# A change to a kernel

A Trainium2 kernel in Tile for eight cores. Each change is traced through the code before it is run; then its result is given, and at the end why.

## The inputs

From the reference program:

~~~python
kernel_name = 'mk_recurrent_d1_jaxref_r4_ee0288'
~~~

The reference program's inputs, by name, type and shape, before any split over the cores:

~~~text
L0_attn_x: bfloat16 [16, 512, 256]
L0_attn_norm_w: bfloat16 [256]
L0_attn_norm_b: bfloat16 [256]
L0_attn_in_proj_w: bfloat16 [1288, 256]
L0_attn_conv_w: bfloat16 [768, 4]
L0_attn_conv_b: bfloat16 [768]
L0_attn_dt_bias: bfloat16 [8]
L0_attn_A_log: bfloat16 [8]
L0_attn_D: bfloat16 [8]
L0_attn_rms_w: bfloat16 [512]
L0_attn_out_proj_w: bfloat16 [256, 512]
L0_ffn_tile_sigs: bfloat16 [8, 256]
L0_ffn_W: bfloat16 [8, 256, 256]
L0_ffn_b: bfloat16 [8, 256]
~~~

## The kernel

This version passes the check below.

~~~python
import contextlib
from concourse import mybir
import concourse.bass as bass
from concourse.libnrt import PhysicalAddress, get_dma_mask_from_physical, logical_to_physical_core_id
F32 = mybir.dt.float32
BF = mybir.dt.bfloat16
I32 = mybir.dt.int32
U32 = mybir.dt.uint32
AF = mybir.ActivationFunctionType
OP = mybir.AluOpType
AX = mybir.AxisListType
ET = mybir.EngineType
EPS = 1e-5
NT = 15
PIECES = ((0, 2), (2, 4), (4, 6), (6, 7), (7, 8))
def input_shard_spec():
    return {"L0_attn_x": (("core_a", "core_b", "hbm"), None, None)}
def kernel(tc, ins, outs):
    nc = tc.nc
    x, out = ins["L0_attn_x"], outs[0]
    V, S, G, P, Y = nc.vector, nc.scalar, nc.gpsimd, nc.tensor, nc.sync
    with contextlib.ExitStack() as es:
        cpool = es.enter_context(tc.sbuf_pool(name="consts", bufs=1))
        wk = es.enter_context(tc.sbuf_pool(name="work", bufs=2))
        pp = es.enter_context(tc.psum_pool(name="ps", bufs=1))
        dr = es.enter_context(tc.tile_pool(name="dr", bufs=1, space=bass.MemoryType.DRAM))
        man = es.enter_context(contextlib.ExitStack())
        man.enter_context(tc.manual_schedule(engines={ET.PE, ET.Activation, ET.Pool}))
        def C(shape, dt, name):
            return cpool.tile(shape, dt, name=name)
        NB = {"mm": 3, "la": 2, "st": 2, "o": 1}
        def PS(tag):
            return pp.tile([128, 512], F32, name=tag, tag=tag, bufs=NB[tag])
        X = C([128, 8, 256], BF, "X")
        vn = C([4, 128], BF, "vn")
        vr = C([10, 128], BF, "vr")
        cwn = C([6, 512], BF, "cwn")
        Wdn = C([8, 256], BF, "Wdn")
        Wn = C([128, 10, 256], BF, "Wn")
        Won = C([128, 2, 512], BF, "Won")
        fW = C([128, 16, 256], BF, "fW")
        fb = C([1, 8, 256], BF, "fb")
        h8 = C([128, 3, 8], BF, "h8")
        sg = C([8, 256], BF, "sg")
        ipw = ins["L0_attn_in_proj_w"]
        def rows_of(name):
            return ins[name][:].rearrange("(a p) -> a p", p=128)
        Y.dma_start(out=X[:, 0:4, :], in_=x[0, :, :].rearrange("(t p) d -> p t d", p=128))
        Y.dma_start(out=vn[0:2, :], in_=rows_of("L0_attn_norm_w"))
        Y.dma_start(out=vn[2:4, :], in_=rows_of("L0_attn_norm_b"))
        Y.dma_start(out=X[:, 4:8, :], in_=x[1, :, :].rearrange("(t p) d -> p t d", p=128))
        S.dma_start(out=Wn[:, 4:10, :], in_=ipw[512:1280, :].rearrange("(t p) d -> p t d", p=128))
        S.dma_start(out=h8[:, 1, :], in_=ins["L0_attn_A_log"][:].partition_broadcast(128))
        Y.dma_start(out=cwn[:], in_=ins["L0_attn_conv_w"][:, :].rearrange("(a p) k -> a (p k)", p=128))
        Y.dma_start(out=vr[0:6, :], in_=rows_of("L0_attn_conv_b"))
        Y.dma_start(out=vr[6:10, :], in_=rows_of("L0_attn_rms_w"))
        Y.dma_start(out=Wn[:, 0:4, :], in_=ipw[0:512, :].rearrange("(t p) d -> p t d", p=128))
        Y.dma_start(out=Won[:], in_=ins["L0_attn_out_proj_w"][:, :].rearrange("(t p) c -> p t c", p=128))
        Y.dma_start(out=fW[:], in_=ins["L0_ffn_W"][:, :, :].rearrange("e (k p) n -> p (e k) n", p=128))
        Y.dma_start(out=fb[:], in_=ins["L0_ffn_b"][:, :].rearrange("(o e) n -> o e n", o=1))
        idb = C([128, 128], BF, "idb")
        G.memset(idb[:], 1.0)
        G.affine_select(out=idb[:], in_=idb[:], compare_op=OP.is_equal, fill=0.0, base=0, pattern=[[-1, 128]], channel_multiplier=1)
        G.dma_start(out=Wdn[:], in_=ipw[1280:1288, :])
        G.dma_start(out=sg[:], in_=ins["L0_ffn_tile_sigs"][:, :])
        G.dma_start(out=h8[:, 0, :], in_=ins["L0_attn_dt_bias"][:].partition_broadcast(128))
        G.dma_start(out=h8[:, 2, :], in_=ins["L0_attn_D"][:].partition_broadcast(128))
        onf = C([128, 128], F32, "onf")
        G.memset(onf[:], 1.0)
        onb = C([128, 128], BF, "onb")
        G.memset(onb[:], 1.0)
        zero = C([128, 256], BF, "zero")
        G.memset(zero[:], 0.0)
        U = C([128, 128], F32, "U")
        G.affine_select(out=U[:], in_=onf[:], compare_op=OP.is_ge, fill=0.0, base=0, pattern=[[1, 128]], channel_multiplier=-1)
        SL = C([128, 128], F32, "SL")
        G.affine_select(out=SL[:], in_=onf[:], compare_op=OP.is_gt, fill=0.0, base=0, pattern=[[-1, 128]], channel_multiplier=1)
        SLb = C([128, 128], BF, "SLb")
        G.affine_select(out=SLb[:], in_=onb[:], compare_op=OP.is_gt, fill=0.0, base=0, pattern=[[-1, 128]], channel_multiplier=1)
        SUb = C([128, 128], BF, "SUb")
        G.affine_select(out=SUb[:], in_=onb[:], compare_op=OP.is_gt, fill=0.0, base=0, pattern=[[1, 128]], channel_multiplier=-1)
        PRE = C([128, 12, 516], BF, "PRE")
        G.memset(PRE[:, :, 0:3], 0.0)
        thr = C([128, 8, 8], F32, "thr")
        G.iota(thr[:], pattern=[[0, 8], [128, 8]], base=0, channel_multiplier=0, allow_small_or_imprecise_dtypes=True)
        before = C([128, 8, 8], F32, "before")
        G.memset(before[:], 128.0)
        G.affine_select(out=before[:], in_=before[:], compare_op=OP.is_gt, fill=0.0, base=0, pattern=[[1, 8], [-1, 8]], channel_multiplier=0)
        slot = C([128, NT, 8], F32, "slot")
        G.iota(slot[:], pattern=[[128, NT], [0, 8]], base=0, channel_multiplier=0, allow_small_or_imprecise_dtypes=True)
        tie = C([128, 64], F32, "tie")
        G.iota(tie[:].rearrange("p (t e) -> p t e", e=8), pattern=[[0, 8], [-1, 8]], base=8, channel_multiplier=0, allow_small_or_imprecise_dtypes=True)
        eps = C([128, 1], F32, "eps")
        G.memset(eps[:], EPS)
        U8 = C([128, 128, 8], BF, "U8")
        G.affine_select(out=U8[:], in_=onb[:, 0:1].unsqueeze(2).to_broadcast([128, 128, 8]), compare_op=OP.is_ge, fill=0.0, base=0, pattern=[[1, 128], [0, 8]], channel_multiplier=-1)
        wl = C([128, 3, 64], F32, "wl")
        G.memset(wl[:], 0.0)
        onr = C([128, 1], BF, "onr")
        G.memset(onr[:], 1.0 / 512)
        eA = C([128, 8], F32, "eA")
        S.activation(eA[:], h8[:, 1, :], AF.Exp)
        warm = C([128, 1], F32, "warm")
        S.activation(warm[:], onf[:, 0:1], AF.Sqrt)
        hot = C([128, 512], BF, "hot")
        V.memset(hot[:], 0.0)
        def heat(n):
            for _ in range(n):
                ph = PS("o")
                P.matmul(ph[:], lhsT=hot[:, 0:128], rhs=hot[:], start=True, stop=True)
        def tr(dst, srcs):
            pt = PS("mm")
            ptb = pt[:].bitcast(BF).rearrange("p (k c) -> p k c", k=2)
            for i, src in enumerate(srcs):
                for k in range(2):
                    P.transpose(ptb[:, k, i * 128:(i + 1) * 128], src(k), idb[:])
            S.activation(dst, ptb[:, :, 0:128 * len(srcs)], AF.Copy)
        WT = C([128, 2, 1280], BF, "WT")
        WdT = C([128, 2, 8], BF, "WdT")
        xT = C([128, 2, 1024], BF, "xT")
        def wtr(c0, n):
            tr(WT[:, :, 128 * c0:128 * (c0 + n)], [lambda k, c=c: Wn[:, c, 128 * k:128 * k + 128] for c in range(c0, c0 + n)])
        mv = C([128, 8, 2], F32, "mv")
        st = C([128, 8, 6], F32, "st")
        rr = C([128, 2, 8], F32, "rr")
        rv = C([128, 2, 8], F32, "rv")
        XH = C([128, 8, 256], BF, "XH")
        XN = C([128, 8, 256], BF, "XN")
        xnT = C([128, 2, 1024], BF, "xnT")
        def stats(b):
            tb = slice(4 * b, 4 * b + 4)
            for t in range(4 * b, 4 * b + 4):
                V.bn_stats(out=st[:, t, :], in_=X[:, t, :])
            for t in range(4 * b, 4 * b + 4):
                V.bn_aggr(out=mv[:, t, :], in_=st[:, t, :])
            V.tensor_scalar(rr[:, 0, tb], mv[:, tb, 1], EPS, None, OP.add)
            V.scalar_tensor_tensor(out=rr[:, 1, tb], in0=rr[:, 0, tb], scalar=EPS, in1=mv[:, tb, 1], op0=OP.mult, op1=OP.add)
        def norm(b):
            tb = slice(4 * b, 4 * b + 4)
            S.activation(rv[:, :, tb], rr[:, :, tb], AF.Sqrt)
            V.reciprocal(out=rv[:, :, tb], in_=rv[:, :, tb])
            for t in range(4 * b, 4 * b + 4):
                V.tensor_scalar(XH[:, t, :], X[:, t, :], mv[:, t, 0:1], rv[:, 1, t:t + 1], OP.subtract, OP.mult)
        def flip(b):
            pt = PS("mm")
            ptb = pt[:].bitcast(BF).rearrange("p (k c) -> p k c", k=2)
            for i in range(4):
                for k in range(2):
                    P.transpose(ptb[:, k, i * 128:(i + 1) * 128], XH[:, 4 * b + i, k * 128:(k + 1) * 128], idb[:])
            for k in range(2):
                V.tensor_scalar(xnT[:, k, 512 * b:512 * b + 512], ptb[:, k, :], nw[:, k:k + 1], nb[:, k:k + 1], OP.mult, OP.add)
        def pre(b, cts, eng):
            for ct in cts:
                pq = PS("mm")
                for k in range(2):
                    P.matmul(pq[:], lhsT=WT[:, k, 512 + 128 * ct:640 + 128 * ct], rhs=xnT[:, k, 512 * b:512 * b + 512], start=k == 0, stop=k == 1)
                if eng is S:
                    S.activation(PRE[:, 6 * b + ct, 3:515], pq[:], AF.Copy)
                else:
                    V.tensor_copy(out=PRE[:, 6 * b + ct, 3:515], in_=pq[:])
        def xtr(b):
            tr(xT[:, :, 512 * b:512 * b + 512], [lambda k, t=t: X[:, t, 128 * k:128 * k + 128] for t in range(4 * b, 4 * b + 4)])
        heat(5)
        stats(0)
        norm(0)
        wtr(8, 2)
        heat(2)
        vec = C([128, 40], F32, "vec")
        nw, nb, cb, rw, cwv = vec[:, 0:2], vec[:, 2:4], vec[:, 4:10], vec[:, 10:14], vec[:, 14:38]
        pvn = PS("la")
        pvnb = pvn[:].bitcast(BF)
        P.transpose(pvnb[:, 0:4], vn[:], idb[:4, :4])
        V.tensor_copy(out=vec[:, 0:4], in_=pvnb[:, 0:4])
        flip(0)
        wtr(4, 4)
        stats(1)
        norm(1)
        S.activation(warm[:], onf[:, 0:1], AF.Softplus)
        sa = C([8, 256], F32, "sa")
        sn = C([8, 256], F32, "sn")
        sm = C([8, 1], F32, "sm")
        sp = C([8, 256], BF, "sp")
        V.tensor_scalar(sa[:], sg[:], 0.0, None, OP.is_gt)
        V.scalar_tensor_tensor(out=sn[:], in0=sg[:], scalar=0.0, in1=sa[:], op0=OP.is_lt, op1=OP.subtract)
        V.reduce_sum(out=sm[:], in_=sn[:], axis=AX.X)
        V.tensor_scalar(sm[:], sm[:], 1.0 / 256, None, OP.mult)
        V.tensor_scalar(sp[:], sn[:], sm[:], -1.0, OP.subtract, OP.mult)
        pre(0, (4, 5), S)
        xtr(0)
        pv = PS("la")
        pvb = pv[:].bitcast(BF)
        cw3 = cwn[:].rearrange("a (p k) -> a p k", k=4)
        for k in range(4):
            P.transpose(pvb[:, 14 + 6 * k:20 + 6 * k], cw3[:, :, k], idb[:6, :6])
        P.transpose(pvb[:, 4:14], vr[:], idb[:10, :10])
        for k in range(2):
            P.transpose(pvb[:, 64 + 8 * k:72 + 8 * k], Wdn[:, 128 * k:128 * k + 128], idb[:8, :8])
            P.transpose(pvb[:, 80 + 8 * k:88 + 8 * k], sp[:, 128 * k:128 * k + 128], idb[:8, :8])
        V.tensor_copy(out=vec[:, 4:38], in_=pvb[:, 4:38])
        sT = C([128, 2, 8], BF, "sT")
        V.tensor_copy(out=sT[:], in_=pvb[:, 80:96].rearrange("p (k c) -> p k c", k=2))
        V.tensor_copy(out=WdT[:], in_=pvb[:, 64:80].rearrange("p (k c) -> p k c", k=2))
        dg = C([128, 6, 4, 128], BF, "dg")
        cwv3 = cwv.rearrange("p (k c) -> p c k", c=6)
        for ct in (4, 5, 0, 1, 2, 3):
            G.affine_select(out=dg[:, ct, :, :], in_=cwv3[:, ct, :].unsqueeze(2).to_broadcast([128, 4, 128]), compare_op=OP.is_equal, fill=0.0, base=0, pattern=[[0, 4], [-1, 128]], channel_multiplier=1)
        flip(1)
        xtr(1)
        pd = PS("la")
        for t in range(8):
            for k in range(2):
                P.matmul(pd[:, 8 * t:8 * t + 8], lhsT=xnT[:, k, 128 * t:128 * t + 128], rhs=WdT[:, k, :], start=k == 0, stop=k == 1)
        dv = C([128, 64], F32, "dv")
        V.tensor_tensor(out=dv[:].rearrange("p (t h) -> p t h", h=8), in0=pd[:, 0:64].rearrange("p (t h) -> p t h", h=8), in1=h8[:, 0, :].unsqueeze(1).to_broadcast([128, 8, 8]), op=OP.add)
        dt = C([128, 64], F32, "dt")
        S.activation(dt[:], dv[:], AF.Softplus)
        S.activation(warm[:], onf[:, 0:1], AF.Exp)
        a = C([128, 64], F32, "a")
        V.scalar_tensor_tensor(out=a[:].rearrange("p (t h) -> p t h", h=8), in0=dt[:].rearrange("p (t h) -> p t h", h=8), scalar=-1.0, in1=eA[:].unsqueeze(1).to_broadcast([128, 8, 8]), op0=OP.mult, op1=OP.mult)
        ab = C([128, 64], BF, "ab")
        V.tensor_copy(out=ab[:], in_=a[:])
        psc = PS("st")
        for t in range(8):
            for k in range(2):
                P.matmul(psc[:, 8 * t:8 * t + 8], lhsT=xT[:, k, 128 * t:128 * t + 128], rhs=sT[:, k, :], start=k == 0, stop=k == 1)
        pre(0, (0, 1, 2, 3), S)
        sc3 = psc[:, 0:64].rearrange("p (t e) -> p t e", e=8)
        mx = C([128, 8], F32, "mx")
        V.reduce_max(out=mx[:], in_=sc3, axis=AX.X)
        eq = C([128, 64], F32, "eq")
        eq3 = eq[:].rearrange("p (t e) -> p t e", e=8)
        V.tensor_tensor(out=eq3, in0=sc3, in1=mx[:].unsqueeze(2).to_broadcast([128, 8, 8]), op=OP.is_equal)
        V.tensor_tensor(out=eq[:], in0=eq[:], in1=tie[:], op=OP.mult)
        mx2 = C([128, 8], F32, "mx2")
        V.reduce_max(out=mx2[:], in_=eq3, axis=AX.X)
        mask = C([128, 64], BF, "mask")
        V.tensor_tensor(out=mask[:].rearrange("p (t e) -> p t e", e=8), in0=eq3, in1=mx2[:].unsqueeze(2).to_broadcast([128, 8, 8]), op=OP.is_equal)
        pp0 = PS("st")
        P.matmul(pp0[:, 0:64], lhsT=SUb[:], rhs=mask[:], start=True, stop=False, skip_group_check=True)
        for d in range(1, 8):
            P.matmul(pp0[:, 8 * d:64], lhsT=onb[:], rhs=mask[:, 0:64 - 8 * d], start=False, stop=d == 7, skip_group_check=True)
        for t in range(8):
            P.matmul(pp0[:, 64:72], lhsT=onb[:], rhs=mask[:, 8 * t:8 * t + 8], start=t == 0, stop=t == 7)
        g64 = C([128, 8, 8], F32, "g64")
        ntl = C([128, 8], F32, "ntl")
        V.tensor_tensor(out=g64[:], in0=pp0[:, 64:72].unsqueeze(2).to_broadcast([128, 8, 8]), in1=thr[:], op=OP.is_gt)
        V.reduce_sum(out=ntl[:], in_=g64[:], axis=AX.X)
        bas = C([128, 8], F32, "bas")
        V.tensor_tensor(out=g64[:], in0=ntl[:].unsqueeze(1).to_broadcast([128, 8, 8]), in1=before[:], op=OP.mult)
        V.reduce_sum(out=bas[:], in_=g64[:], axis=AX.X)
        ps8 = C([128, 8, 8], F32, "ps8")
        V.tensor_tensor(out=ps8[:], in0=pp0[:, 0:64].rearrange("p (t e) -> p t e", e=8), in1=bas[:].unsqueeze(1).to_broadcast([128, 8, 8]), op=OP.add)
        V.tensor_tensor(out=ps8[:], in0=ps8[:], in1=mask[:].rearrange("p (t e) -> p t e", e=8), op=OP.mult)
        posi = C([128, 8], U32, "posi")
        pos = C([128, 8], F32, "pos")
        V.reduce_sum(out=pos[:], in_=ps8[:], axis=AX.X)
        V.tensor_copy(out=posi[:], in_=pos[:])
        for t in range(8):
            V.tensor_scalar(XN[:, t, :], X[:, t, :], mv[:, t, 0:1], rv[:, 0, t:t + 1], OP.subtract, OP.mult)
        xg = dr.tile([NT * 128, 256], BF, name="xg")
        og = dr.tile([NT * 128, 256], BF, name="og")
        xgT = C([128, 2, NT * 128], BF, "xgT")
        xgs = C([128, NT, 256], BF, "xgs")
        sync = mybir.DependencyInfo(mybir.DependencyClass.Sync, mybir.DependencyReason.DATA)
        clear = Y.dma_start(out=xg[:].rearrange("(j p) d -> p j d", p=128), in_=zero[:].unsqueeze(1).to_broadcast([128, NT, 256])).ins
        puts = []
        for t in range(8):
            put = G.indirect_dma_start(out=xg[:], out_offset=bass.IndirectOffsetOnAxis(ap=posi[:, t:t + 1], axis=0), in_=XN[:, t, :], in_offset=None).ins
            for other in puts:
                tc.declare_no_dep(put, other, reason="distinct rows")
            if puts:
                tc.add_manual_dep(put, clear.name, sync, reason="rows cleared first")
            puts.append(put)
        get = Y.dma_start(out=xgs[:], in_=xg[:].rearrange("(j p) d -> p j d", p=128)).ins
        for put in puts:
            tc.add_manual_dep(get, put.name, sync, reason="all rows placed")
        Lb = C([128, 8, 8, 128], BF, "Lb")
        def decay(t):
            Ua = wk.tile([128, 128, 8], BF, name="Ua")
            V.tensor_tensor(out=Ua[:], in0=ab[:, 8 * t:8 * t + 8].unsqueeze(1).to_broadcast([128, 128, 8]), in1=U8[:], op=OP.mult)
            for hh in range(2):
                pl = PS("la")
                P.matmul(pl[:], lhsT=SLb[:], rhs=Ua[:, :, 4 * hh:4 * hh + 4].rearrange("p l h -> p h l"), start=True, stop=True)
                S.activation(Lb[:, t, 4 * hh:4 * hh + 4, :], pl[:].rearrange("p (h l) -> p h l", h=4), AF.Exp)
        order = [(4,), (5,), (0,), (1,), (2,), (3,)]
        for t in range(2):
            decay(t)
            pre(1, order[t], V)
        pa = PS("o")
        P.matmul(pa[:, 0:64], lhsT=SL[:], rhs=a[:], start=True, stop=True)
        P.matmul(pa[:, 64:128], lhsT=onf[:], rhs=a[:], start=True, stop=True)
        P.matmul(pa[0:64, 128:256], lhsT=a[:], rhs=U[:], start=True, stop=True)
        Eac = C([64, 128], BF, "Eac")
        S.activation(Eac[:], pa[0:64, 128:256], AF.Exp)
        dE = dr.tile([64, 128], BF, name="dE")
        Y.dma_start(out=dE[:], in_=Eac[:])
        Eb = C([128, 6, 8, 128], BF, "Eb")
        for b in range(2):
            Y.dma_start(out=Eb[:, 3 * b:3 * b + 3, :, :], in_=dE[32 * b + 8:32 * b + 32, :].partition_broadcast(128))
        tot = C([128, 64], F32, "tot")
        V.tensor_copy(out=tot[:], in_=pa[:, 64:128])
        V.tensor_copy(out=wl[:, 0, :], in_=pa[:, 0:64])
        V.tensor_tensor(out=wl[:, 1, 0:56], in0=wl[:, 0, 0:56], in1=tot[:, 8:64], op=OP.add)
        V.tensor_tensor(out=wl[:, 2, 0:48], in0=wl[:, 1, 0:48], in1=tot[:, 16:64], op=OP.add)
        wd = C([128, 3, 64], BF, "wd")
        S.activation(wd[:], wl[:], AF.Exp)
        for t in range(2, 8):
            decay(t)
            if t < 6:
                pre(1, order[t], V)
        wtr(0, 4)
        WoT = C([128, 4, 256], BF, "WoT")
        pt = PS("mm")
        ptb = pt[:].bitcast(BF).rearrange("p (c e) -> p c e", c=4)
        for ct in range(4):
            for e in range(2):
                P.transpose(ptb[:, ct, e * 128:(e + 1) * 128], Won[:, e, ct * 128:(ct + 1) * 128], idb[:])
        for ct in range(4):
            V.tensor_scalar(WoT[:, ct, :], ptb[:, ct, :], rw[:, ct:ct + 1], None, OP.mult)
        ends = C([128, 8], F32, "ends")
        V.scalar_tensor_tensor(out=ends[:], in0=ntl[:], scalar=128.0, in1=bas[:], op0=OP.mult, op1=OP.add)
        gs = C([128, NT, 8], F32, "gs")
        V.tensor_tensor(out=gs[:], in0=slot[:], in1=ends[:].unsqueeze(1).to_broadcast([128, NT, 8]), op=OP.is_ge)
        eid = C([128, NT], F32, "eid")
        V.reduce_sum(out=eid[:], in_=gs[:], axis=AX.X)
        eidi = C([128, NT], I32, "eidi")
        V.tensor_scalar(eidi[:], eid[:], 7.0, None, OP.min)
        xB = C([128, 6, 1024], BF, "xB")
        zT = C([128, 4, 1024], BF, "zT")
        dD = C([128, 4, 128], BF, "dD")
        Dc = C([128, 4], F32, "Dc")
        G.tensor_copy(out=Dc[0:64, :], in_=h8[0:64, 2, 0:8:2])
        G.tensor_copy(out=Dc[64:128, :], in_=h8[64:128, 2, 1:8:2])
        G.affine_select(out=dD[:], in_=Dc[:].unsqueeze(2).to_broadcast([128, 4, 128]), compare_op=OP.is_equal, fill=0.0, base=0, pattern=[[0, 4], [-1, 128]], channel_multiplier=1)
        def conv(b, cts):
            tb = slice(512 * b, 512 * b + 512)
            for ct in cts:
                pq = PS("mm")
                for k in range(4):
                    P.matmul(pq[:], lhsT=dg[:, ct, k, :], rhs=PRE[:, 6 * b + ct, k:k + 512], start=k == 0, stop=k == 3)
                S.activation(xB[:, ct, tb], pq[:], AF.Silu, bias=cb[:, ct:ct + 1])
        XS = C([128, 8, 640], BF, "XS")
        prev = C([128, 6, 512], BF, "prev")
        Q = XH
        gg = xT[:].rearrange("p k (t d) -> p (k t) d", d=256)
        def masks(t):
            ts_ = slice(128 * t, 128 * t + 128)
            pcb = PS("st")
            P.matmul(pcb[:, 0:128], lhsT=xB[:, 4, ts_], rhs=xB[:, 5, ts_], start=True, stop=True)
            CB = wk.tile([128, 128], BF, name="CB")
            V.tensor_tensor(out=CB[:], in0=pcb[:, 0:128], in1=U[:], op=OP.mult)
            V.tensor_tensor(out=Lb[:, t, :, :], in0=Lb[:, t, :, :], in1=CB[:].unsqueeze(1).to_broadcast([128, 8, 128]), op=OP.mult)
            if t % 4:
                E = Eb[:, 3 * (t // 4) + t % 4 - 1, :, :]
                V.tensor_tensor(out=E, in0=E, in1=xB[:, 5, ts_].unsqueeze(1).to_broadcast([128, 8, 128]), op=OP.mult)
        def rows(t):
            ts_ = slice(128 * t, 128 * t + 128)
            pt = PS("la")
            ptb = pt[:].bitcast(BF)
            nct = 5 if t % 4 < 3 else 4
            for ct in range(nct):
                P.transpose(ptb[:, 128 * ct:128 * ct + 128], xB[:, ct, ts_], idb[:])
            V.tensor_tensor(out=XS[:, t, 0:512].rearrange("p (d h) -> p d h", h=8), in0=ptb[:, 0:512].rearrange("p (h d) -> p d h", h=8), in1=dt[:, 8 * t:8 * t + 8].unsqueeze(1).to_broadcast([128, 64, 8]), op=OP.mult)
            if nct == 5:
                S.activation(XS[:, t, 512:640], ptb[:, 512:640], AF.Copy)
        def states(b, z):
            pst = PS("o")
            for c in range(z):
                t = 4 * b + c
                xd = wk.tile([128, 512], BF, name="xd", bufs=3)
                V.tensor_tensor(out=xd[:].rearrange("p (d h) -> p d h", h=8), in0=XS[:, t, 0:512].rearrange("p (d h) -> p d h", h=8), in1=wd[:, z - c - 1, 8 * t:8 * t + 8].unsqueeze(1).to_broadcast([128, 64, 8]), op=OP.mult)
                P.matmul(pst[:], lhsT=XS[:, t, 512:640], rhs=xd[:], start=c == 0, stop=c == z - 1)
            S.activation(prev[:, 3 * b + z - 1, :], pst[:], AF.Copy)
        ygs = {}
        def head(t):
            c = t % 4
            ts_ = slice(128 * t, 128 * t + 128)
            py = PS("la")
            for h in range(8):
                ct, ph = h // 2, 64 * (h % 2)
                o = py[ph:ph + 64, 128 * ct:128 * ct + 128]
                P.matmul(o, lhsT=XS[:, t, h:512:8], rhs=Lb[:, t, h, :], start=(h < 2), stop=False, tile_position=(0, ph), skip_group_check=True)
            if c:
                for h in range(8):
                    ct, ph = h // 2, 64 * (h % 2)
                    o = py[ph:ph + 64, 128 * ct:128 * ct + 128]
                    P.matmul(o, lhsT=prev[:, 3 * (t // 4) + c - 1, h:512:8], rhs=Eb[:, 3 * (t // 4) + c - 1, h, :], start=False, stop=False, tile_position=(0, ph), skip_group_check=True)
            for ct in range(4):
                P.matmul(py[:, 128 * ct:128 * ct + 128], lhsT=dD[:, ct, :], rhs=xB[:, ct, ts_], start=False, stop=ct == 3, skip_group_check=True)
            yg = wk.tile([128, 4, 128], BF, name="yg")
            V.tensor_tensor(out=yg[:], in0=py[:].rearrange("p (a l) -> p a l", a=4), in1=zT[:, :, ts_], op=OP.mult)
            ysq = wk.tile([128, 4, 128], BF, name="ysq")
            S.activation(ysq[:], yg[:], AF.Square)
            ygs[t] = yg, ysq
        OUTs = [C([128, p1 - p0, 256], BF, f"OUT{i}") for i, (p0, p1) in enumerate(PIECES)]
        every = [C([128, 7, p1 - p0, 256], BF, f"every{i}") for i, (p0, p1) in enumerate(PIECES)]
        piece_of = {t: (i, t - p0) for i, (p0, p1) in enumerate(PIECES) for t in range(p0, p1)}
        pos_ = {}
        def tail(t):
            yg, ysq = ygs[t]
            po = PS("mm")
            for ct in range(4):
                P.matmul(po[:, 0:256], lhsT=yg[:, ct, :], rhs=WoT[:, ct, :], start=ct == 0, stop=ct == 3)
            for ct in range(4):
                P.matmul(po[:, 256:257], lhsT=ysq[:, ct, :], rhs=onr[:], start=ct == 0, stop=ct == 3)
            ms = wk.tile([128, 1], F32, name="ms")
            S.activation(ms[:], po[:, 256:257], AF.Sqrt, bias=eps[:])
            V.reciprocal(out=ms[:], in_=ms[:])
            pos_[t] = po, ms
        def final(t):
            i, j = piece_of[t]
            po, ms = pos_[t]
            o = OUTs[i][:, j, :]
            s2 = wk.tile([128, 256], BF, name="s2")
            V.scalar_tensor_tensor(out=s2[:], in0=po[:, 0:256], scalar=ms[:], in1=gg[:, t, :], op0=OP.mult, op1=OP.mult)
            V.tensor_tensor(out=o, in0=s2[:], in1=Q[:, t, :], op=OP.add)
        go = xgs
        fW4 = fW[:].rearrange("p (e k) n -> p e k n", k=2)
        def sorted_rows(j0):
            n = min(4, NT - j0)
            pt = PS("mm")
            ptb = pt[:].bitcast(BF).rearrange("p (k c) -> p k c", k=2)
            for j in range(n):
                for k in range(2):
                    P.transpose(ptb[:, k, j * 128:(j + 1) * 128], xgs[:, j0 + j, k * 128:(k + 1) * 128], idb[:])
            S.activation(xgT[:, :, 128 * j0:128 * (j0 + n)], ptb[:, :, 0:128 * n], AF.Copy)
        def ffn(j0):
            n = min(2, NT - j0)
            pf = PS("mm")
            for j in range(j0, j0 + n):
                o = pf[:, 256 * (j - j0):256 * (j - j0) + 256]
                e = P.value_load(eidi[0:1, j:j + 1], min_val=0, max_val=7)
                P.matmul(o, lhsT=onb[0:1, :], rhs=fb[:, bass.ds(e, 1), :], start=True, stop=False)
                for k in range(2):
                    P.matmul(o, lhsT=xgT[:, k, 128 * j:128 * j + 128], rhs=fW4[:, bass.ds(e, 1), k, :], start=False, stop=k == 1)
            S.activation(go[:, j0:j0 + n, :], pf[:, 0:256 * n].rearrange("p (j d) -> p j d", d=256), AF.Silu)
        def unload(j0, j1):
            Y.dma_start(out=og[128 * j0:128 * j1, :].rearrange("(j p) d -> p j d", p=128), in_=go[:, j0:j1, :])
        def unsort():
            for t in range(8):
                G.indirect_dma_start(out=gg[:, t, :], out_offset=None, in_=og[:], in_offset=bass.IndirectOffsetOnAxis(ap=posi[:, t:t + 1], axis=0))
        def gate(t, E):
            E.tensor_tensor(out=Q[:, t, :], in0=XN[:, t, :], in1=gg[:, t, :], op=OP.mult)
            E.tensor_tensor(out=Q[:, t, :], in0=Q[:, t, :], in1=X[:, t, :], op=OP.add)
        def zed1(b, ct):
            tb = slice(512 * b, 512 * b + 512)
            pq = PS("mm")
            for k in range(2):
                P.matmul(pq[:], lhsT=WT[:, k, 128 * ct:128 + 128 * ct], rhs=xnT[:, k, tb], start=k == 0, stop=k == 1)
            S.activation(zT[:, ct, tb], pq[:], AF.Silu)
        conv(0, (4, 5, 0))
        masks(0)
        conv(0, (1,))
        masks(1)
        sorted_rows(0)
        conv(0, (2,))
        masks(2)
        ffn(0)
        conv(0, (3,))
        masks(3)
        ffn(2)
        sorted_rows(4)
        conv(1, (4,))
        ffn(4)
        rows(0)
        conv(1, (5,))
        ffn(6)
        sorted_rows(8)
        unload(0, 8)
        rows(1)
        conv(1, (0,))
        ffn(8)
        rows(2)
        conv(1, (1,))
        ffn(10)
        sorted_rows(12)
        unload(8, 12)
        rows(3)
        conv(1, (2,))
        ffn(12)
        states(0, 1)
        conv(1, (3,))
        ffn(14)
        unload(12, 15)
        unsort()
        states(0, 2)
        zed1(0, 0)
        zed1(0, 1)
        masks(4)
        states(0, 3)
        zed1(0, 2)
        rows(4)
        zed1(0, 3)
        masks(5)
        rows(5)
        zed1(1, 0)
        rows(6)
        zed1(1, 1)
        masks(6)
        rows(7)
        zed1(1, 2)
        zed1(1, 3)
        masks(7)
        head(0)
        states(1, 1)
        head(1)
        tail(0)
        gate(0, V)
        final(0)
        states(1, 2)
        head(2)
        tail(1)
        gate(1, V)
        final(1)
        man.close()
        cc = es.enter_context(tc.collective(replica_groups=[list(range(8))], shared_outs=[e[:] for e in every], sems=len(PIECES)))
        def send(i):
            for arm in tc.SwitchCoreId([ET.Pool]):
                rank = arm.logical % 8
                phys = [logical_to_physical_core_id(arm.logical - rank + r, arm.node_id_4, trn_type="TRN2") for r in range(8)]
                masks_ = [get_dma_mask_from_physical(p, phys[0]) for p in phys]
                if rank:
                    to = PhysicalAddress.from_phys(phys[0], node_id=arm.node_id_4)
                    cc.remote_dma(every[i][:, rank - 1, :, :].rearrange("p t d -> p (t d)"), OUTs[i][:].rearrange("p t d -> p (t d)"), remote_sem=cc.sems[i], pid=to.pnc, routing_id=arm.pa.rid, dma_engine_mask=masks_[rank])
                else:
                    if i == 0:
                        cc.wait_entry_barrier(synchronizes=[every[0][:]])
                    cc.wait_inc(cc.sems[i], sum(bin(m).count("1") for m in masks_[1:]), acquire=[every[i][:]])
        def store(i):
            p0, p1 = PIECES[i]
            b, c0 = p0 // 4, p0 % 4
            for arm in tc.SwitchCoreId([ET.SP]):
                if arm.logical % 8 == 0:
                    o = out.rearrange("(r b) (t p) d -> b p r t d", b=2, p=128)[b]
                    Y.dma_start(out=o[:, 0, c0:c0 + p1 - p0, :], in_=OUTs[i][:])
                    for t in range(p1 - p0):
                        Y.dma_start(out=o[:, 1:8, c0 + t, :], in_=every[i][:, :, t, :])
        send(0)
        states(1, 3)
        head(3)
        tail(2)
        gate(2, V)
        final(2)
        head(4)
        tail(3)
        gate(3, V)
        final(3)
        send(1)
        head(5)
        tail(4)
        gate(4, V)
        final(4)
        head(6)
        tail(5)
        gate(5, V)
        final(5)
        send(2)
        head(7)
        tail(6)
        gate(6, V)
        final(6)
        send(3)
        tail(7)
        gate(7, V)
        final(7)
        send(4)
        for i in range(len(PIECES)):
            store(i)
~~~

## The check

Each version is built for the chip and then run in the instruction-level simulator with its race detector on. The run must end, and the outputs must be finite and agree with the reference within bounds. A version can fail by a data race, a semaphore race, a deadlock, NaN or inf, wrong values, a read of memory that it has not written, or a refusal by the build. The simulator fills memory that was never written with NaN and refuses most reads of bytes that still belong to an earlier tile. Tile gives a tile its slot at its first write; tiles of one tag take their slots in the order in which the code first writes them, while other ready work may be reordered; a deadlock over slots is found when the kernel is built.

## Change 1, to the kernel above

~~~diff
--- before.py
+++ after.py
@@ -25,7 +25,7 @@
         pp = es.enter_context(tc.psum_pool(name="ps", bufs=1))
         dr = es.enter_context(tc.tile_pool(name="dr", bufs=1, space=bass.MemoryType.DRAM))
         man = es.enter_context(contextlib.ExitStack())
-        man.enter_context(tc.manual_schedule(engines={ET.PE, ET.Activation, ET.Pool}))
+        man.enter_context(tc.manual_schedule(engines={ET.PE, ET.Activation, ET.Pool, ET.DVE}))
         def C(shape, dt, name):
             return cpool.tile(shape, dt, name=name)
         NB = {"mm": 3, "la": 2, "st": 2, "o": 1}
@@ -45,32 +45,53 @@
         ipw = ins["L0_attn_in_proj_w"]
         def rows_of(name):
             return ins[name][:].rearrange("(a p) -> a p", p=128)
-        Y.dma_start(out=X[:, 0:4, :], in_=x[0, :, :].rearrange("(t p) d -> p t d", p=128))
-        Y.dma_start(out=vn[0:2, :], in_=rows_of("L0_attn_norm_w"))
-        Y.dma_start(out=vn[2:4, :], in_=rows_of("L0_attn_norm_b"))
+        for t0 in (0, 2):
+            Y.dma_start(out=X[:, t0:t0 + 2, :], in_=x[0, 128 * t0:128 * t0 + 256, :].rearrange("(t p) d -> p t d", p=128))
+        S.dma_start(out=h8[:, 1, :], in_=ins["L0_attn_A_log"][:].partition_broadcast(128))
         Y.dma_start(out=X[:, 4:8, :], in_=x[1, :, :].rearrange("(t p) d -> p t d", p=128))
-        S.dma_start(out=Wn[:, 4:10, :], in_=ipw[512:1280, :].rearrange("(t p) d -> p t d", p=128))
-        S.dma_start(out=h8[:, 1, :], in_=ins["L0_attn_A_log"][:].partition_broadcast(128))
+        S.dma_start(out=Wn[:, 8:10, :], in_=ipw[1024:1280, :].rearrange("(t p) d -> p t d", p=128))
+        Y.dma_start(out=Wn[:, 4:8, :], in_=ipw[512:1024, :].rearrange("(t p) d -> p t d", p=128))
         Y.dma_start(out=cwn[:], in_=ins["L0_attn_conv_w"][:, :].rearrange("(a p) k -> a (p k)", p=128))
         Y.dma_start(out=vr[0:6, :], in_=rows_of("L0_attn_conv_b"))
         Y.dma_start(out=vr[6:10, :], in_=rows_of("L0_attn_rms_w"))
-        Y.dma_start(out=Wn[:, 0:4, :], in_=ipw[0:512, :].rearrange("(t p) d -> p t d", p=128))
-        Y.dma_start(out=Won[:], in_=ins["L0_attn_out_proj_w"][:, :].rearrange("(t p) c -> p t c", p=128))
-        Y.dma_start(out=fW[:], in_=ins["L0_ffn_W"][:, :, :].rearrange("e (k p) n -> p (e k) n", p=128))
-        Y.dma_start(out=fb[:], in_=ins["L0_ffn_b"][:, :].rearrange("(o e) n -> o e n", o=1))
         idb = C([128, 128], BF, "idb")
         G.memset(idb[:], 1.0)
         G.affine_select(out=idb[:], in_=idb[:], compare_op=OP.is_equal, fill=0.0, base=0, pattern=[[-1, 128]], channel_multiplier=1)
+        G.dma_start(out=sg[:], in_=ins["L0_ffn_tile_sigs"][:, :])
+        G.dma_start(out=vn[0:2, :], in_=rows_of("L0_attn_norm_w"))
+        G.dma_start(out=vn[2:4, :], in_=rows_of("L0_attn_norm_b"))
         G.dma_start(out=Wdn[:], in_=ipw[1280:1288, :])
-        G.dma_start(out=sg[:], in_=ins["L0_ffn_tile_sigs"][:, :])
         G.dma_start(out=h8[:, 0, :], in_=ins["L0_attn_dt_bias"][:].partition_broadcast(128))
-        G.dma_start(out=h8[:, 2, :], in_=ins["L0_attn_D"][:].partition_broadcast(128))
         onf = C([128, 128], F32, "onf")
         G.memset(onf[:], 1.0)
         onb = C([128, 128], BF, "onb")
         G.memset(onb[:], 1.0)
         zero = C([128, 256], BF, "zero")
         G.memset(zero[:], 0.0)
+        eps = C([128, 1], F32, "eps")
+        G.memset(eps[:], EPS)
+        PRE = C([128, 12, 516], BF, "PRE")
+        G.memset(PRE[:, :, 0:3], 0.0)
+        xg = dr.tile([NT * 128, 256], BF, name="xg")
+        og = dr.tile([NT * 128, 256], BF, name="og")
+        clear = Y.dma_start(out=xg[:].rearrange("(j p) d -> p j d", p=128), in_=zero[:].unsqueeze(1).to_broadcast([128, NT, 256])).ins
+        Y.dma_start(out=Wn[:, 0:4, :], in_=ipw[0:512, :].rearrange("(t p) d -> p t d", p=128))
+        Y.dma_start(out=Won[:], in_=ins["L0_attn_out_proj_w"][:, :].rearrange("(t p) c -> p t c", p=128))
+        Y.dma_start(out=fW[:], in_=ins["L0_ffn_W"][:, :, :].rearrange("e (k p) n -> p (e k) n", p=128))
+        Y.dma_start(out=fb[:], in_=ins["L0_ffn_b"][:, :].rearrange("(o e) n -> o e n", o=1))
+        Y.dma_start(out=h8[:, 2, :], in_=ins["L0_attn_D"][:].partition_broadcast(128))
+        sa = C([8, 256], F32, "sa")
+        sn = C([8, 256], F32, "sn")
+        sm = C([8, 1], F32, "sm")
+        sp = C([8, 256], BF, "sp")
+        def sig_a():
+            G.tensor_scalar(sa[:], sg[:], 0.0, None, OP.is_lt)
+            G.tensor_scalar(sn[:], sg[:], 0.0, None, OP.is_gt)
+            G.tensor_tensor(out=sn[:], in0=sn[:], in1=sa[:], op=OP.subtract)
+        def sig_b():
+            S.activation(sa[:], sn[:], AF.Copy, scale=1.0 / 256, accum_out=sm[:])
+        def sig_c():
+            G.tensor_scalar(sp[:], sn[:], sm[:], None, OP.subtract)
         U = C([128, 128], F32, "U")
         G.affine_select(out=U[:], in_=onf[:], compare_op=OP.is_ge, fill=0.0, base=0, pattern=[[1, 128]], channel_multiplier=-1)
         SL = C([128, 128], F32, "SL")
@@ -79,8 +100,7 @@
         G.affine_select(out=SLb[:], in_=onb[:], compare_op=OP.is_gt, fill=0.0, base=0, pattern=[[-1, 128]], channel_multiplier=1)
         SUb = C([128, 128], BF, "SUb")
         G.affine_select(out=SUb[:], in_=onb[:], compare_op=OP.is_gt, fill=0.0, base=0, pattern=[[1, 128]], channel_multiplier=-1)
-        PRE = C([128, 12, 516], BF, "PRE")
-        G.memset(PRE[:, :, 0:3], 0.0)
+        sig_a()
         thr = C([128, 8, 8], F32, "thr")
         G.iota(thr[:], pattern=[[0, 8], [128, 8]], base=0, channel_multiplier=0, allow_small_or_imprecise_dtypes=True)
         before = C([128, 8, 8], F32, "before")
@@ -90,8 +110,7 @@
         G.iota(slot[:], pattern=[[128, NT], [0, 8]], base=0, channel_multiplier=0, allow_small_or_imprecise_dtypes=True)
         tie = C([128, 64], F32, "tie")
         G.iota(tie[:].rearrange("p (t e) -> p t e", e=8), pattern=[[0, 8], [-1, 8]], base=8, channel_multiplier=0, allow_small_or_imprecise_dtypes=True)
-        eps = C([128, 1], F32, "eps")
-        G.memset(eps[:], EPS)
+        sig_c()
         U8 = C([128, 128, 8], BF, "U8")
         G.affine_select(out=U8[:], in_=onb[:, 0:1].unsqueeze(2).to_broadcast([128, 128, 8]), compare_op=OP.is_ge, fill=0.0, base=0, pattern=[[1, 128], [0, 8]], channel_multiplier=-1)
         wl = C([128, 3, 64], F32, "wl")
@@ -101,15 +120,15 @@
         eA = C([128, 8], F32, "eA")
         S.activation(eA[:], h8[:, 1, :], AF.Exp)
         warm = C([128, 1], F32, "warm")
-        S.activation(warm[:], onf[:, 0:1], AF.Sqrt)
+        S.activation(warm[:], eA[:, 0:1], AF.Sqrt)
         hot = C([128, 512], BF, "hot")
         V.memset(hot[:], 0.0)
         def heat(n):
             for _ in range(n):
                 ph = PS("o")
                 P.matmul(ph[:], lhsT=hot[:, 0:128], rhs=hot[:], start=True, stop=True)
-        def tr(dst, srcs):
-            pt = PS("mm")
+        def tr(dst, srcs, tag="mm"):
+            pt = PS(tag)
             ptb = pt[:].bitcast(BF).rearrange("p (k c) -> p k c", k=2)
             for i, src in enumerate(srcs):
                 for k in range(2):
@@ -127,26 +146,32 @@
         XH = C([128, 8, 256], BF, "XH")
         XN = C([128, 8, 256], BF, "XN")
         xnT = C([128, 2, 1024], BF, "xnT")
-        def stats(b):
+        def bn(t):
+            V.bn_stats(out=st[:, t, :], in_=X[:, t, :])
+        def var(b):
             tb = slice(4 * b, 4 * b + 4)
-            for t in range(4 * b, 4 * b + 4):
-                V.bn_stats(out=st[:, t, :], in_=X[:, t, :])
             for t in range(4 * b, 4 * b + 4):
                 V.bn_aggr(out=mv[:, t, :], in_=st[:, t, :])
             V.tensor_scalar(rr[:, 0, tb], mv[:, tb, 1], EPS, None, OP.add)
             V.scalar_tensor_tensor(out=rr[:, 1, tb], in0=rr[:, 0, tb], scalar=EPS, in1=mv[:, tb, 1], op0=OP.mult, op1=OP.add)
-        def norm(b):
+        def root(b):
             tb = slice(4 * b, 4 * b + 4)
             S.activation(rv[:, :, tb], rr[:, :, tb], AF.Sqrt)
+        def inv(b):
+            tb = slice(4 * b, 4 * b + 4)
             V.reciprocal(out=rv[:, :, tb], in_=rv[:, :, tb])
-            for t in range(4 * b, 4 * b + 4):
-                V.tensor_scalar(XH[:, t, :], X[:, t, :], mv[:, t, 0:1], rv[:, 1, t:t + 1], OP.subtract, OP.mult)
+        def xh(t):
+            V.tensor_scalar(XH[:, t, :], X[:, t, :], mv[:, t, 0:1], rv[:, 1, t:t + 1], OP.subtract, OP.mult)
+        def xn(t):
+            G.tensor_scalar(XN[:, t, :], X[:, t, :], mv[:, t, 0:1], rv[:, 0, t:t + 1], OP.subtract, OP.mult)
         def flip(b):
             pt = PS("mm")
             ptb = pt[:].bitcast(BF).rearrange("p (k c) -> p k c", k=2)
             for i in range(4):
                 for k in range(2):
                     P.transpose(ptb[:, k, i * 128:(i + 1) * 128], XH[:, 4 * b + i, k * 128:(k + 1) * 128], idb[:])
+            return ptb
+        def affine(b, ptb):
             for k in range(2):
                 V.tensor_scalar(xnT[:, k, 512 * b:512 * b + 512], ptb[:, k, :], nw[:, k:k + 1], nb[:, k:k + 1], OP.mult, OP.add)
         def pre(b, cts, eng):
@@ -159,34 +184,39 @@
                 else:
                     V.tensor_copy(out=PRE[:, 6 * b + ct, 3:515], in_=pq[:])
         def xtr(b):
-            tr(xT[:, :, 512 * b:512 * b + 512], [lambda k, t=t: X[:, t, 128 * k:128 * k + 128] for t in range(4 * b, 4 * b + 4)])
+            tr(xT[:, :, 512 * b:512 * b + 512], [lambda k, t=t: X[:, t, 128 * k:128 * k + 128] for t in range(4 * b, 4 * b + 4)], "st")
         heat(5)
-        stats(0)
-        norm(0)
+        for t in range(4):
+            bn(t)
+        var(0)
+        root(0)
+        xtr(0)
+        sig_b()
         wtr(8, 2)
-        heat(2)
+        bn(4)
+        inv(0)
+        for t in range(4):
+            xh(t)
         vec = C([128, 40], F32, "vec")
         nw, nb, cb, rw, cwv = vec[:, 0:2], vec[:, 2:4], vec[:, 4:10], vec[:, 10:14], vec[:, 14:38]
         pvn = PS("la")
         pvnb = pvn[:].bitcast(BF)
         P.transpose(pvnb[:, 0:4], vn[:], idb[:4, :4])
         V.tensor_copy(out=vec[:, 0:4], in_=pvnb[:, 0:4])
-        flip(0)
+        xtr(1)
         wtr(4, 4)
-        stats(1)
-        norm(1)
+        f0 = flip(0)
+        bn(5)
+        bn(6)
+        affine(0, f0)
+        bn(7)
+        var(1)
+        for t in range(4):
+            xn(t)
+        pre(0, (4, 5), S)
+        root(1)
         S.activation(warm[:], onf[:, 0:1], AF.Softplus)
-        sa = C([8, 256], F32, "sa")
-        sn = C([8, 256], F32, "sn")
-        sm = C([8, 1], F32, "sm")
-        sp = C([8, 256], BF, "sp")
-        V.tensor_scalar(sa[:], sg[:], 0.0, None, OP.is_gt)
-        V.scalar_tensor_tensor(out=sn[:], in0=sg[:], scalar=0.0, in1=sa[:], op0=OP.is_lt, op1=OP.subtract)
-        V.reduce_sum(out=sm[:], in_=sn[:], axis=AX.X)
-        V.tensor_scalar(sm[:], sm[:], 1.0 / 256, None, OP.mult)
-        V.tensor_scalar(sp[:], sn[:], sm[:], -1.0, OP.subtract, OP.mult)
-        pre(0, (4, 5), S)
-        xtr(0)
+        inv(1)
         pv = PS("la")
         pvb = pv[:].bitcast(BF)
         cw3 = cwn[:].rearrange("a (p k) -> a p k", k=4)
@@ -196,73 +226,87 @@
         for k in range(2):
             P.transpose(pvb[:, 64 + 8 * k:72 + 8 * k], Wdn[:, 128 * k:128 * k + 128], idb[:8, :8])
             P.transpose(pvb[:, 80 + 8 * k:88 + 8 * k], sp[:, 128 * k:128 * k + 128], idb[:8, :8])
-        V.tensor_copy(out=vec[:, 4:38], in_=pvb[:, 4:38])
         sT = C([128, 2, 8], BF, "sT")
         V.tensor_copy(out=sT[:], in_=pvb[:, 80:96].rearrange("p (k c) -> p k c", k=2))
+        for t in range(4, 8):
+            xh(t)
+            xn(t)
         V.tensor_copy(out=WdT[:], in_=pvb[:, 64:80].rearrange("p (k c) -> p k c", k=2))
-        dg = C([128, 6, 4, 128], BF, "dg")
-        cwv3 = cwv.rearrange("p (k c) -> p c k", c=6)
-        for ct in (4, 5, 0, 1, 2, 3):
-            G.affine_select(out=dg[:, ct, :, :], in_=cwv3[:, ct, :].unsqueeze(2).to_broadcast([128, 4, 128]), compare_op=OP.is_equal, fill=0.0, base=0, pattern=[[0, 4], [-1, 128]], channel_multiplier=1)
-        flip(1)
-        xtr(1)
-        pd = PS("la")
-        for t in range(8):
-            for k in range(2):
-                P.matmul(pd[:, 8 * t:8 * t + 8], lhsT=xnT[:, k, 128 * t:128 * t + 128], rhs=WdT[:, k, :], start=k == 0, stop=k == 1)
-        dv = C([128, 64], F32, "dv")
-        V.tensor_tensor(out=dv[:].rearrange("p (t h) -> p t h", h=8), in0=pd[:, 0:64].rearrange("p (t h) -> p t h", h=8), in1=h8[:, 0, :].unsqueeze(1).to_broadcast([128, 8, 8]), op=OP.add)
-        dt = C([128, 64], F32, "dt")
-        S.activation(dt[:], dv[:], AF.Softplus)
-        S.activation(warm[:], onf[:, 0:1], AF.Exp)
-        a = C([128, 64], F32, "a")
-        V.scalar_tensor_tensor(out=a[:].rearrange("p (t h) -> p t h", h=8), in0=dt[:].rearrange("p (t h) -> p t h", h=8), scalar=-1.0, in1=eA[:].unsqueeze(1).to_broadcast([128, 8, 8]), op0=OP.mult, op1=OP.mult)
-        ab = C([128, 64], BF, "ab")
-        V.tensor_copy(out=ab[:], in_=a[:])
         psc = PS("st")
         for t in range(8):
             for k in range(2):
                 P.matmul(psc[:, 8 * t:8 * t + 8], lhsT=xT[:, k, 128 * t:128 * t + 128], rhs=sT[:, k, :], start=k == 0, stop=k == 1)
-        pre(0, (0, 1, 2, 3), S)
+        pre(0, (0, 1), S)
+        f1 = flip(1)
+        pre(0, (2,), S)
         sc3 = psc[:, 0:64].rearrange("p (t e) -> p t e", e=8)
         mx = C([128, 8], F32, "mx")
-        V.reduce_max(out=mx[:], in_=sc3, axis=AX.X)
         eq = C([128, 64], F32, "eq")
         eq3 = eq[:].rearrange("p (t e) -> p t e", e=8)
+        mx2 = C([128, 8], F32, "mx2")
+        mask = C([128, 64], BF, "mask")
+        V.reduce_max(out=mx[:], in_=sc3, axis=AX.X)
+        V.tensor_copy(out=vec[:, 4:38], in_=pvb[:, 4:38])
         V.tensor_tensor(out=eq3, in0=sc3, in1=mx[:].unsqueeze(2).to_broadcast([128, 8, 8]), op=OP.is_equal)
         V.tensor_tensor(out=eq[:], in0=eq[:], in1=tie[:], op=OP.mult)
-        mx2 = C([128, 8], F32, "mx2")
         V.reduce_max(out=mx2[:], in_=eq3, axis=AX.X)
-        mask = C([128, 64], BF, "mask")
         V.tensor_tensor(out=mask[:].rearrange("p (t e) -> p t e", e=8), in0=eq3, in1=mx2[:].unsqueeze(2).to_broadcast([128, 8, 8]), op=OP.is_equal)
+        affine(1, f1)
         pp0 = PS("st")
         P.matmul(pp0[:, 0:64], lhsT=SUb[:], rhs=mask[:], start=True, stop=False, skip_group_check=True)
         for d in range(1, 8):
             P.matmul(pp0[:, 8 * d:64], lhsT=onb[:], rhs=mask[:, 0:64 - 8 * d], start=False, stop=d == 7, skip_group_check=True)
         for t in range(8):
             P.matmul(pp0[:, 64:72], lhsT=onb[:], rhs=mask[:, 8 * t:8 * t + 8], start=t == 0, stop=t == 7)
+        pd = PS("la")
+        for t in range(8):
+            for k in range(2):
+                P.matmul(pd[:, 8 * t:8 * t + 8], lhsT=xnT[:, k, 128 * t:128 * t + 128], rhs=WdT[:, k, :], start=k == 0, stop=k == 1)
+        pre(0, (3,), S)
         g64 = C([128, 8, 8], F32, "g64")
         ntl = C([128, 8], F32, "ntl")
+        bas = C([128, 8], F32, "bas")
+        ps8 = C([128, 8, 8], F32, "ps8")
+        posi = C([128, 8], U32, "posi")
+        pos = C([128, 8], F32, "pos")
+        dv = C([128, 64], F32, "dv")
+        dt = C([128, 64], F32, "dt")
+        a = C([128, 64], F32, "a")
+        ab = C([128, 64], BF, "ab")
         V.tensor_tensor(out=g64[:], in0=pp0[:, 64:72].unsqueeze(2).to_broadcast([128, 8, 8]), in1=thr[:], op=OP.is_gt)
+        V.tensor_tensor(out=dv[:].rearrange("p (t h) -> p t h", h=8), in0=pd[:, 0:64].rearrange("p (t h) -> p t h", h=8), in1=h8[:, 0, :].unsqueeze(1).to_broadcast([128, 8, 8]), op=OP.add)
         V.reduce_sum(out=ntl[:], in_=g64[:], axis=AX.X)
-        bas = C([128, 8], F32, "bas")
+        S.activation(dt[:], dv[:], AF.Softplus)
+        S.activation(warm[:], onf[:, 0:1], AF.Exp)
         V.tensor_tensor(out=g64[:], in0=ntl[:].unsqueeze(1).to_broadcast([128, 8, 8]), in1=before[:], op=OP.mult)
         V.reduce_sum(out=bas[:], in_=g64[:], axis=AX.X)
-        ps8 = C([128, 8, 8], F32, "ps8")
+        V.scalar_tensor_tensor(out=a[:].rearrange("p (t h) -> p t h", h=8), in0=dt[:].rearrange("p (t h) -> p t h", h=8), scalar=-1.0, in1=eA[:].unsqueeze(1).to_broadcast([128, 8, 8]), op0=OP.mult, op1=OP.mult)
         V.tensor_tensor(out=ps8[:], in0=pp0[:, 0:64].rearrange("p (t e) -> p t e", e=8), in1=bas[:].unsqueeze(1).to_broadcast([128, 8, 8]), op=OP.add)
+        V.tensor_copy(out=ab[:], in_=a[:])
         V.tensor_tensor(out=ps8[:], in0=ps8[:], in1=mask[:].rearrange("p (t e) -> p t e", e=8), op=OP.mult)
-        posi = C([128, 8], U32, "posi")
-        pos = C([128, 8], F32, "pos")
+        Lb = C([128, 8, 8, 128], BF, "Lb")
+        Uas = {}
+        def spread(t):
+            Uas[t] = wk.tile([128, 128, 8], BF, name="Ua")
+            V.tensor_tensor(out=Uas[t][:], in0=ab[:, 8 * t:8 * t + 8].unsqueeze(1).to_broadcast([128, 128, 8]), in1=U8[:], op=OP.mult)
+        def decay(t):
+            for hh in range(2):
+                pl = PS("la")
+                P.matmul(pl[:], lhsT=SLb[:], rhs=Uas[t][:, :, 4 * hh:4 * hh + 4].rearrange("p l h -> p h l"), start=True, stop=True)
+                S.activation(Lb[:, t, 4 * hh:4 * hh + 4, :], pl[:].rearrange("p (h l) -> p h l", h=4), AF.Exp)
+        spread(0)
         V.reduce_sum(out=pos[:], in_=ps8[:], axis=AX.X)
+        spread(1)
         V.tensor_copy(out=posi[:], in_=pos[:])
-        for t in range(8):
-            V.tensor_scalar(XN[:, t, :], X[:, t, :], mv[:, t, 0:1], rv[:, 0, t:t + 1], OP.subtract, OP.mult)
-        xg = dr.tile([NT * 128, 256], BF, name="xg")
-        og = dr.tile([NT * 128, 256], BF, name="og")
+        dg = C([128, 6, 4, 128], BF, "dg")
+        cwv3 = cwv.rearrange("p (k c) -> p c k", c=6)
+        def diag(ct):
+            G.affine_select(out=dg[:, ct, :, :], in_=cwv3[:, ct, :].unsqueeze(2).to_broadcast([128, 4, 128]), compare_op=OP.is_equal, fill=0.0, base=0, pattern=[[0, 4], [-1, 128]], channel_multiplier=1)
+        diag(4)
+        diag(5)
         xgT = C([128, 2, NT * 128], BF, "xgT")
         xgs = C([128, NT, 256], BF, "xgs")
         sync = mybir.DependencyInfo(mybir.DependencyClass.Sync, mybir.DependencyReason.DATA)
-        clear = Y.dma_start(out=xg[:].rearrange("(j p) d -> p j d", p=128), in_=zero[:].unsqueeze(1).to_broadcast([128, NT, 256])).ins
         puts = []
         for t in range(8):
             put = G.indirect_dma_start(out=xg[:], out_offset=bass.IndirectOffsetOnAxis(ap=posi[:, t:t + 1], axis=0), in_=XN[:, t, :], in_offset=None).ins
@@ -274,40 +318,42 @@
         get = Y.dma_start(out=xgs[:], in_=xg[:].rearrange("(j p) d -> p j d", p=128)).ins
         for put in puts:
             tc.add_manual_dep(get, put.name, sync, reason="all rows placed")
-        Lb = C([128, 8, 8, 128], BF, "Lb")
-        def decay(t):
-            Ua = wk.tile([128, 128, 8], BF, name="Ua")
-            V.tensor_tensor(out=Ua[:], in0=ab[:, 8 * t:8 * t + 8].unsqueeze(1).to_broadcast([128, 128, 8]), in1=U8[:], op=OP.mult)
-            for hh in range(2):
-                pl = PS("la")
-                P.matmul(pl[:], lhsT=SLb[:], rhs=Ua[:, :, 4 * hh:4 * hh + 4].rearrange("p l h -> p h l"), start=True, stop=True)
-                S.activation(Lb[:, t, 4 * hh:4 * hh + 4, :], pl[:].rearrange("p (h l) -> p h l", h=4), AF.Exp)
+        for ct in range(4):
+            diag(ct)
         order = [(4,), (5,), (0,), (1,), (2,), (3,)]
-        for t in range(2):
-            decay(t)
-            pre(1, order[t], V)
         pa = PS("o")
-        P.matmul(pa[:, 0:64], lhsT=SL[:], rhs=a[:], start=True, stop=True)
-        P.matmul(pa[:, 64:128], lhsT=onf[:], rhs=a[:], start=True, stop=True)
-        P.matmul(pa[0:64, 128:256], lhsT=a[:], rhs=U[:], start=True, stop=True)
         Eac = C([64, 128], BF, "Eac")
-        S.activation(Eac[:], pa[0:64, 128:256], AF.Exp)
         dE = dr.tile([64, 128], BF, name="dE")
-        Y.dma_start(out=dE[:], in_=Eac[:])
         Eb = C([128, 6, 8, 128], BF, "Eb")
-        for b in range(2):
-            Y.dma_start(out=Eb[:, 3 * b:3 * b + 3, :, :], in_=dE[32 * b + 8:32 * b + 32, :].partition_broadcast(128))
         tot = C([128, 64], F32, "tot")
-        V.tensor_copy(out=tot[:], in_=pa[:, 64:128])
-        V.tensor_copy(out=wl[:, 0, :], in_=pa[:, 0:64])
-        V.tensor_tensor(out=wl[:, 1, 0:56], in0=wl[:, 0, 0:56], in1=tot[:, 8:64], op=OP.add)
-        V.tensor_tensor(out=wl[:, 2, 0:48], in0=wl[:, 1, 0:48], in1=tot[:, 16:64], op=OP.add)
         wd = C([128, 3, 64], BF, "wd")
-        S.activation(wd[:], wl[:], AF.Exp)
-        for t in range(2, 8):
+        for t in range(8):
             decay(t)
             if t < 6:
                 pre(1, order[t], V)
+            if t < 6:
+                spread(t + 2)
+            if t == 0:
+                P.matmul(pa[:, 0:64], lhsT=SL[:], rhs=a[:], start=True, stop=True)
+                P.matmul(pa[:, 64:128], lhsT=onf[:], rhs=a[:], start=True, stop=True)
+                P.matmul(pa[0:64, 128:256], lhsT=a[:], rhs=U[:], start=True, stop=True)
+            if t == 1:
+                S.activation(Eac[:], pa[0:64, 128:256], AF.Exp)
+                Y.dma_start(out=dE[:], in_=Eac[:])
+                for b in range(2):
+                    Y.dma_start(out=Eb[:, 3 * b:3 * b + 3, :, :], in_=dE[32 * b + 8:32 * b + 32, :].partition_broadcast(128))
+            if t == 2:
+                V.tensor_copy(out=tot[:], in_=pa[:, 64:128])
+                V.tensor_copy(out=wl[:, 0, :], in_=pa[:, 0:64])
+            if t == 3:
+                V.tensor_tensor(out=wl[:, 1, 0:56], in0=wl[:, 0, 0:56], in1=tot[:, 8:64], op=OP.add)
+            if t == 4:
+                V.tensor_tensor(out=wl[:, 2, 0:48], in0=wl[:, 1, 0:48], in1=tot[:, 16:64], op=OP.add)
+        S.activation(wd[:], wl[:], AF.Exp)
+        man2 = es.enter_context(contextlib.ExitStack())
+        man.close()
+        man = man2
+        man.enter_context(tc.manual_schedule(engines={ET.PE, ET.Activation, ET.Pool}))
         wtr(0, 4)
         WoT = C([128, 4, 256], BF, "WoT")
         pt = PS("mm")
~~~

### Trace

**1. The hunks in order.**
- DVE joins the `manual_schedule` engines.
- The loads move. `X` batch 0 is split in two, `Wn` in three, `vn` goes to Pool and `h8[:, 2, :]` goes to SP. `eps`, `PRE`, `xg`, `og` and `clear` come earlier.
- `sa`, `sn`, `sm`, `sp` are now declared early. Their work is split into `sig_a` (Pool), `sig_b` (ACT) and `sig_c` (Pool). `sig_a()` is called after `SUb` and `sig_c()` after `tie`.
- `warm` reads `eA`. `tr` gains a tag, and `xtr` uses "st".
- `stats`/`norm` become `bn`, `var`, `root`, `inv`, `xh`, `xn`. `flip` returns its PSUM view to `affine`. `xn` moves to Pool.
- `sig_b()` is called after `xtr(0)`. The V signature block goes.
- The routing chain and the dt chain are interleaved. `decay` splits into `spread` and `decay`. `diag` moves around the scatters.
- `pa` work moves into the decay loop. The manual region is closed and re-entered without DVE.

**2. Moved loads.** Does `X[:, t0:t0 + 2, :]` cover batch 0? t0=0 takes rows 0..255 into tiles 0,1. t0=2 takes rows 256..511 into tiles 2,3. `Wn` is filled as 8:10 from 1024:1280, 4:8 from 512:1024 and 0:4 from 0:512. That is all ten tiles with matching rows. `clear` reads `zero` after `G.memset(zero[:], 0.0)`, which now precedes it in the text. `vn` is written by two Pool DMAs before `P.transpose(pvnb[:, 0:4], vn[:], ...)`. Each closes.

**3. Signature arithmetic.** The old code formed `sn` = lt − gt, then (`sn` − mean)·(−1), which is sign minus mean sign. The new `sig_a` forms `sa` = lt and `sn` = gt − lt. `sig_b` copies with scale 1/256 and accumulates 256 values into `sm`, the mean. `sig_c` forms `sn` − `sm`. The algebra agrees, provided the three run as a, b, c. Pool and ACT touch only SBUF tiles here, so the operands are legal by memory.

**4. Call order of the three helpers.** Where is each called? The text gives:
- `sig_a()` after the `SUb` affine_select;
- `sig_c()` after `G.iota(tie...)`, before `U8`;
- then `U8`, `wl`, `onr`, `eA`, `warm`, `hot`, all the function definitions and `heat(5)`;
- then `bn` for t=0..3, `var(0)`, `root(0)`, `xtr(0)`, and only then `sig_b()`.

The definitions do not emit instructions; the calls do. So the trace holds a, c, b.

**5. What that order means for `sm`.** Who writes `sm` before `G.tensor_scalar(sp[:], sn[:], sm[:], None, OP.subtract)`? The only writer in the printed code is `accum_out=sm[:]` in `sig_b`. No memset of `sm` exists, and the V reduction that used to write it is removed. Tile derives dependencies from the access history as instructions are traced. When `sig_c` is traced, `sm` has no earlier write, so no read-after-write edge to `sig_b` can be recorded. `sig_b` comes later as a write after a read, so its edge points the wrong way: ACT must wait until Pool has read `sm`.

Could scheduling rescue it? Pool is a manual engine and keeps code order, and the write-after-read edge holds ACT back. No legal order lets `sig_b` run before `sig_c`. The read meets a `sm` that has never been written, on every schedule. Since a tile takes its slot at its first write, at `sig_c` `sm` does not even own bytes by a write. Whether the builder objects or the simulator finds the unwritten bytes is not shown in the printed lines. The fault itself is the read of unwritten memory.

**6. Reach of the bad value.** `sp` is transposed into `pvb[:, 80 + 8 * k:88 + 8 * k]`, copied to `sT`, multiplied into `psc`, and decides `mask`, `pos` and `posi`. Had the run carried on, NaN would enter the scores. This stands after the read itself.

**7. PSUM "mm", three slots.** First writes run `wtr(8,2)`→0, `wtr(4,4)`→1, `flip(0)`→2, pre 4→0, pre 5→1, pre 0→2, pre 1→0, `flip(1)`→1, pre 2→2, pre 3→0. Does pre 0 need slot 2 before `affine(0, f0)` has run? On DVE `affine(0, f0)` stands before `var(1)`, and pre 4 needs `xnT` from it anyway. `affine(1, f1)` holds slot 1, which is next wanted by pre(1) of the decay loop, later on PE. No cycle here.

**8. PSUM "st" and "la".** "st": `xtr(0)`→0, `xtr(1)`→1, `psc`→0, `pp0`→1. Both xtr tiles are emptied by ACT copies that depend only on `X` and `idb`. "la": `pvn`→0, `pv`→1, `pd`→0, then decay t=0 takes 1 and 0. `pv` ends with `V.tensor_copy(out=vec[:, 4:38], ...)`, which precedes `mask` and hence everything feeding `pd`. `pd` ends with `dv`, ahead of `ab` and `spread(0)`.

**9. DVE in code order.** Does any V line wait on later V work? `reduce_max` on `sc3` needs `psc` on PE, behind `pv` and before `flip(1)`. `affine(1, f1)` needs `xh(4..7)`, already issued. `g64` needs `pp0` from `mask`, earlier. `dv` needs `pd`, which needs `affine(1)`, earlier. `a` needs `dt` on ACT, after `dv`. The chain runs forward.

**10. `spread` and `decay`.** "Ua" has two slots: `spread(0)`, `spread(1)`, then at t=0 `decay(0)` reads slot 0 before `spread(2)` writes it. At t=3 `decay(3)` frees slot 1 for `spread(5)`. At t=5 `spread(7)` is the last, and t=7 reads it. `wl` rows 0,1,2 are written at t=2,3,4, ahead of `S.activation(wd[:], wl[:], AF.Exp)`. Those indices are sound.

**11. `xn` and `diag` on Pool.** `xn(0..3)` follows `inv(0)` in the text, and `xn(4..7)` follows `inv(1)`. All come before the scatters that read `XN`. `diag(4)` reads `cwv` after the copy to `vec[:, 4:38]`. Pool never touches PSUM in these lines.

**12. Weighing.** Slots, loads and DVE order come out sound. One fault remains, certain on every schedule and early: `sig_c()` reads `sm` before its sole writer `sig_b()`. The forecast is a read of never-written memory, with a build objection or a NaN report as weaker alternatives for the same fault.

Verdict before the run: it reads memory that it has not written, or goes out of bounds (chance of passing: 4 in 100).

### Result

The version read memory that it had not written, or went out of bounds.

~~~text
concourse.bass_interp.WorkerFailure: Worker process crashed during simulation: 1 (exit code 1), 2 (exit code 1), 3 (exit code 1), 4 (exit code 1), 6 (exit code 1), 7 (exit code 1), 8 (exit code 1)
Worker 1 raised RuntimeError: Attempt to read data for sbuf tensor sm_155 (id: 25) accessed memory that's uninitialized
(The other workers' errors are in this exception's `raised`, and on stderr.)
~~~

## Trying a fix

Step 5 found this fault. The message names `sm_155`, an SBUF tensor read while uninitialized: `sig_c()` after `tie` precedes `sig_b()`, the only writer. A repair must trace the Pool subtraction after that write; moving `sig_c()` keeps the early Pool constants and ACT order unchanged.

~~~diff
--- before.py
+++ after.py
@@ -111,5 +111,4 @@
         tie = C([128, 64], F32, "tie")
         G.iota(tie[:].rearrange("p (t e) -> p t e", e=8), pattern=[[0, 8], [-1, 8]], base=8, channel_multiplier=0, allow_small_or_imprecise_dtypes=True)
-        sig_c()
         U8 = C([128, 128, 8], BF, "U8")
         G.affine_select(out=U8[:], in_=onb[:, 0:1].unsqueeze(2).to_broadcast([128, 128, 8]), compare_op=OP.is_ge, fill=0.0, base=0, pattern=[[1, 128], [0, 8]], channel_multiplier=-1)
@@ -193,4 +192,5 @@
         xtr(0)
         sig_b()
+        sig_c()
         wtr(8, 2)
         bn(4)
~~~

The three calls now run as a, b, c, so Tile records the dependency from `accum_out=sm[:]` to the Pool read. Pool waits for ACT after `root(0)` and `xtr(0)`; their constants come earlier on Pool and their statistics from DVE, so no cycle appears. `sp` is still ready ahead of its transposes in code order. No space is added. The remaining risk is a second fault in the rearranged schedule, or an accumulator output that does not overwrite `sm`; both seem unlikely. Chance of passing: 88 in 100.

The patched version passed the check.

The run confirms that the call order was the fault and that no second fault lay behind it in this check; the patched version was not run on a chip. The patch cures the fault. It gives up the early Pool subtraction: Pool now waits there for ACT's accumulation before `xn(0)` to `xn(3)`. Calling `sig_b()` ahead of the early `sig_c()` is another place to mend, at the price of ACT's order.

## Why change 1 failed

The rule, from the check, is that a version can fail by a read of memory that it has not written; from the access history Tile orders a read only after writes already traced. The original kernel was protected by `V.reduce_sum(out=sm[:], ...)`, which stood ahead of the use.

A chip would be harmed, by the code (not run): Pool would subtract whatever bytes lay there, and those values feed `sp`, `sT` and the routing scores.

The trace in hindsight. The forecast was right. Step 5 decided it, resting on the call order in step 4.

One slip stands in step 8: `vec[:, 4:38]` "precedes `mask` and hence everything feeding `pd`". The `WdT` copy and `affine(0, f0)` also feed `pd`, and both stand before that copy on DVE; only `affine(1, f1)` follows `mask`. The verdict does not rest on it.

The result settles step 5's open point: the build went through, and the simulator stopped at the read. Step 6's NaN path was not reached. The patched version's pass agrees with steps 7 to 11 finding nothing else.

To carry over. When a block is split into helper functions called at separate places, list the call sites in code order and check that each tile's first writer is called before its first reader. Here an ACT accumulator output was consumed by a Pool helper called earlier.
